# Linear attention block followed by a mixture of attention experts

A Trainium2 kernel in raw Bass, and a series of changes to it. Each change is traced through the code, then its result is given.

The kernel gathers embedding rows, runs a normalized linear attention per tile, ranks the rows by expert, scatters them into per-expert regions, and then runs a causal softmax attention over each tile's routed rows. Each engine has its own program of passes (`run1`, `run2`, `run3`), and within a pass an engine works on several tiles at different shifts, so that a tile moves through the engines like a pipeline. Matmul results go to eight PSUM banks, the scalar and vector engines evacuate them into a small set of reused SBUF buffers, and DMA queues move rows to and from DRAM. All ordering is by hand: each step raises a semaphore in `done`, and `after(eng, step, tile)` awaits the count `tile.t + 1`. In the last phase eight output slots per tile are split between the scalar and Pool engines (`POOL_SLOTS`) and the vector engine (`DVE_SLOTS`), with counts on `o_product`, `o_scaled`, `o_pooled` and `o_added`.

## The inputs

The reference program's inputs, by name, type and shape:

~~~text
x: int32 [64, 128]
L0_tok_token_table: float32 [12500, 128]
L0_tok_op_table: float32 [10, 128]
L0_tok_var_table: float32 [10, 128]
L0_tok_const_table: float32 [10, 128]
L0_tok_struct_table: float32 [10, 128]
L0_tok_special_table: float32 [12460, 128]
L0_attn_W_qkv: float32 [256, 768]
L0_attn_b_qkv: float32 [768]
L0_attn_W_proj: float32 [256, 256]
L0_attn_b_proj: float32 [256]
L0_ffn_sim_matrix: float32 [256, 16]
L0_ffn_gates: float32 [16]
L0_ffn_q_proj: float32 [16, 256, 128]
L0_ffn_k_proj: float32 [16, 256, 128]
L0_ffn_v_proj: float32 [16, 256, 128]
L0_ffn_o_proj: float32 [16, 128, 256]
~~~

## The kernel

This version passes the check below. Parts that the changes do not touch are left out, as marked.

~~~python
from contextlib import ExitStack
import concourse.bass as bass
from concourse import mybir
F32 = mybir.dt.float32
F32R = mybir.dt.float32r
I32 = mybir.dt.int32
U32 = mybir.dt.uint32
ALU = mybir.AluOpType
ACT = mybir.ActivationFunctionType
AX_X = mybir.AxisListType.X
P = 128
LN_EPS = 1e-5
NORM_EPS = 1e-12
DEN_EPS = 1e-6
MASKED = -1.0e30
P1_STEPS = ["ln1_stats", "ln1_moments", "ln2_stats", "ln2_moments", "roots_in", "roots", "centers", "x1_normed", "x1_turned", "x1_T", "x1_lo", "qk_product", "v_product", "qk_negative", "qk_exp", "v_copied",
            "phi", "phi_q_turned", "kv_product", "phi_q_T", "kv_masked", "attn_sums", "attn_den", "attn_z",
            "attn", "h2", "x2_normed", "x2_turned", "x2_T", "logits_product"]
GATE_STEPS = ["gate_scaled", "earlier_rows", "rank_product", "ranks", "position_index"]
P2_STEPS = ["pair_turned", "pair_hi", "pair_lo", "pair_product", "pair_copied"]
DENSE_STEPS = ["dense_stats", "dense_moments", "dense_eps", "dense_root", "dense_x2", "dense_turned", "dense_hi",
               "dense_lo"]
P3_STEPS = ["pair_picked", "first_row", "qkv_sum", "heads_turned", "heads_T", "scores",
            "scores_negmax", "probs", "probs_rsum", "o_weights", "probs_turned", "probs_T", "ao_product",
            "aoT_hi", "aoT_lo", "v_sum", "out_sum"]
class Tile:
    def __init__(self, c, j=None, turns=None):
        self.c, self.j = c, j
        self.p, self.q = c % 2, c % 4
        self.t = c if j is None else j * 4 + c
        self.half = c // 2 if j is None else j * 2 + c // 2
        self.quarter = c // 4 if j is None else j + c // 4
        self.turns, self.eighth = turns, None
        if turns is not None or j is None:
            self.eighth = c // 8 if j is None else turns + c // 8
    def shift(self, k):
        return Tile(self.c + k, self.j, self.turns)
# ... lines 38 to 40 left out
    def inside(self, n):
        return self.j is not None or 0 <= self.c < n
# ... lines 43 to 50 left out
def build(nc, x_turned, embed, W_qkv, b_qkv, W_proj, b_proj, sim_matrix, gates, q_proj, k_proj, v_proj, o_proj, out):
    T, B = x_turned.shape
    C = embed.shape[1]
    CH = C // P
    E = gates.shape[0]
    HD = q_proj.shape[2]
    Y = 3 * HD
    D = 16
    HG = P // D
    G = C // P
    KVW = P + 2
    NUMW = P + HG
    HALF_SCALE = float(HD) ** -0.25
    REGION = (B + 1) * T
    PAIR_TILES = 2 * B + E
    WEIGHTS_FROM, DUMMIES_FROM = 7, 20
    QUAD = 4
    GROUPS = [(t, QUAD) for t in range(0, B - 8, QUAD)] + [(t, 2) for t in range(B - 8, B, 2)]
    N_ROOTS = B + 3
    N_X2, N_RAW = 10, 4
    LAST_STEP = B + 3
    BIAS_LOW = 32
    OSLOT = E // 2
    POOL_SLOTS = (0, 3, 6)
    DVE_SLOTS = [s for s in range(OSLOT) if s not in POOL_SLOTS]
    N_POOLED = 2 * len(POOL_SLOTS) - 2
    assert T == P and HD == P and C == 2 * P and E == 16 and B == 4 * E and PAIR_TILES % 8 == 0
    sorted_x = nc.dram_tensor("sorted_x", [E * REGION + E * P, C], F32, kind="Internal").ap()
    sorted_y = nc.dram_tensor("sorted_y", [PAIR_TILES * P, Y], F32, kind="Internal").ap()
    h2_rows = nc.dram_tensor("h2_rows", [B, T, C], F32, kind="Internal").ap()
    with ExitStack() as ctx:
        def sb(name, shape, dt=F32):
            return ctx.enter_context(nc.sbuf_tensor(name, shape, dt))
        def sem(name):
            return ctx.enter_context(nc.semaphore(name))
# ... lines 86 to 93 left out
        ones_r = sb("ones_r", [P, P], F32R)
        earlier_r = sb("earlier_r", [P, P], F32R)
        ident_r = sb("ident_r", [P, P], F32R)
        causal_r = sb("causal_r", [P, P], F32R)
        zeros = sb("zeros", [P, C])
        minus_half = sb("minus_half", [P, E])
        eps = sb("eps", [P, 3])
        expert_no = sb("expert_no", [P, E])
        region_start = sb("region_start", [P, E])
        tile_no = sb("tile_no", [P, 2])
        tile_row = sb("tile_row", [P, 2])
        waiter = sb("waiter", [P, 8])
        bias = sb("bias", [P, 3 * C], F32R)
# ... lines 107 to 179 left out
        pair_now = [sb(f"pair_now{q}", [P, 2], U32) for q in range(4)]
        w_attn_s = [w[:, :, :].rearrange("p e c -> p (e c)")[:, 0:CH * 3 * C].rearrange("p (c n) -> p c n", c=CH)
                    for w in wo]
        x1T_s = [w[:, :, :].rearrange("p c t -> p (c t)") for w in split[0]]
        headsT = x1T[:, :].rearrange("p (a t) -> p a t", a=2)
        pr = attn[:, P:2 * P]
        prT = pqT[:, 0, :]
        acc_v = [[x1, x2[-1]], [qk_e[:, 0:C], qk_e[:, C:2 * C]]]
        acc_p = [x2T, qk_neg[:, 0:C]]
        wide = [b.rearrange("p (b e) -> p b e", e=E) for b in (
            h4[:, :, :].rearrange("p q c -> p (q c)"), row_x[:, :, :].rearrange("p q c -> p (q c)"),
            y_flat[:, 0:B * E], w_attn[:, :, :].rearrange("p c n -> p (c n)")[:, 0:B * E])]
        gates_shifted = wide[0]
# ... lines 193 to 200 left out
        banks = [ctx.enter_context(nc.psum_tensor(f"bank{b}", [P, 512], F32)) for b in range(8)]
# ... lines 202 to 252 left out
        h2_loaded = sems("h2_loaded", 2)
        stored = sems("stored", 2)
        o_product = sem("o_product")
        o_scaled = sem("o_scaled")
        o_pooled = sem("o_pooled")
        o_added = sem("o_added")
        N_CONSTS = 15
        def quad_done(eng, step, g):
            if g >= 0:
                eng.wait_ge(done[step], g + 1)
        def group_at(last):
            for g, (first, n) in enumerate(GROUPS):
                if first + n - 1 == last:
                    return g
            return None
        def group_of(t):
            return next(g for g, (first, n) in enumerate(GROUPS) if first <= t < first + n)
        def groups_ended(t):
            return sum(first + n - 1 <= t for first, n in GROUPS)
        def scatters_at(step):
            tiles = []
            for first, n in GROUPS:
                at = first + n + 3
                late = first + n > B - 12
                tiles += [t for t in range(first, first + n)
                          if step == at + ((t - first) * n // QUAD // 2 if late else t - first)]
            return tiles
# ... lines 280 to 283 left out
        def over_experts(t, n):
            return t.unsqueeze(2).broadcast_to([P, n, E])
        def weights_at(i):
            n = i - WEIGHTS_FROM
            return [n] if 0 <= n < 3 * E else []
# ... lines 289 to 293 left out
        def after(eng, step, tile):
            if tile.exists:
                eng.wait_ge(done[step] if isinstance(step, str) else step, tile.t + 1)
        def landed_half(eng, by_parity, tile, dmas=1):
            if tile.exists:
                eng.wait_ge(by_parity[tile.p], tile.half * (16 * dmas) + 16 * dmas)
# ... lines 300 to 307 left out
        def scaled_done(eng, tile, s, part=1):
            if tile.exists:
                eng.wait_ge(o_scaled, tile.t * 2 * len(POOL_SLOTS) + 2 * POOL_SLOTS.index(s) + part + 1)
        def pooled_done(eng, tile, s):
            if tile.exists:
                eng.wait_ge(o_pooled, tile.t * N_POOLED + max(2 * POOL_SLOTS.index(s), 1))
        def o_bank(tile, s):
            return ps_o[(tile.t * OSLOT + s) % len(ps_o)]
# ... lines 316 to 321 left out
        def run1(eng, step):
            for c in range(-7, LAST_STEP + 1):
                step(Tile(c))
# ... lines 325 to 327 left out
        def run3(eng, step):
            for c in range(-4, B + 1):
                step(Tile(c))
# ... lines 331 to 368 left out
        def weight_lo(dve, n):
            dve.wait_ge(weights_hi, n + 1)
            dve.tensor_tensor(quarter_of((wq[1], wo[1]), n), like(n), quarter_of((wq[0], wo[0]), n).bitcast(F32),
                              ALU.subtract).then_inc(weights_lo, 1)
# ... lines 373 to 381 left out
            def step1(i):
                if 0 <= i.c - DUMMIES_FROM < E:
                    n = i.c - DUMMIES_FROM
                    if n == 0:
                        sp.wait_ge(consts_ready, N_CONSTS)
                    sp.dma_start(sorted_x[E * REGION + n * P:E * REGION + (n + 1) * P, :], zeros[:, :]
                                 ).then_inc(dummies_zeroed, 16)
                for n in weights_at(i.c):
                    load_weight(sp, n)
                tile = i.shift(2)
                if tile.inside(B):
                    after(sp, "h2", tile)
                    sp.dma_start(h2_rows[tile.t], h2[tile.p][:, :]).then_inc(h2_stored[tile.p], 16)
# ... lines 395 to 448 left out
            def step3(i):
                tile = i.shift(1)
                if tile.inside(B):
                    added_done(sp, tile.shift(-2), DVE_SLOTS[0], 0)
                    sp.dma_start(row_x[:, tile.p, :], h2_rows[tile.t]).then_inc(h2_loaded[tile.p], 16)
                tile = i.shift(-1)
                if tile.inside(B):
                    after(sp, "out_sum", tile)
                    sp.dma_start(out[tile.t], row_x[:, 2 + tile.p, :]).then_inc(stored[tile.p], 16)
# ... lines 458 to 461 left out
        def _(pool):
            def offsets(index):
                return bass.IndirectOffsetOnAxis(ap=index, axis=0)
            def gather_rows(tile):
                if tile.inside(B):
                    pool.indirect_dma_start(out=h[tile.c % 8], out_offset=None, in_=embed,
                                            in_offset=offsets(ids[:, tile.c:tile.c + 1])
                                            ).then_inc(rows_gathered[tile.q], 16)
            pool.memset(bias_raw, 0.0).then_inc(bias_cleared, 1)
            pool.memset(ident[:, :], 0.0).then_inc(ident_ready, 1)
            pool.memset(moments[:, :, :, :], 1.0).then_inc(moments_set, 1)
            pool.wait_ge(ident_ready, 1)
            pool.affine_select(out=ident[:, :], in_=ident[:, :], compare_op=ALU.not_equal, fill=1.0, base=0,
# ... lines 475 to 478 left out
            pool.memset(earlier, 1.0).then_inc(consts_base, 1)
            pool.memset(ones[:, :], 1.0).then_inc(consts_ready, 1)
            pool.memset(minus_half[:, :], -0.5).then_inc(consts_ready, 1)
            pool.wait_ge(ids_loaded, 16)
            gather_rows(Tile(0))
            pool.memset(zeros[:, :], 0.0).then_inc(consts_ready, 1)
            pool.memset(vx[:, :, :], 1.0).then_inc(consts_ready, 1)
            pool.memset(eps[:, 0:2], LN_EPS).then_inc(consts_ready, 1)
            pool.memset(eps[:, 2:3], NORM_EPS).then_inc(consts_ready, 1)
            pool.memset(before_rows[:, :, :].bitcast(F32), 0.0).then_inc(consts_ready, 1)
            pool.iota(expert_no[:, :], pattern=[[1, E]], base=0, channel_multiplier=0,
                      allow_small_or_imprecise_dtypes=True).then_inc(consts_ready, 1)
            pool.iota(tile_no[:, :], pattern=[[P, 2]], base=0, channel_multiplier=1,
                      allow_small_or_imprecise_dtypes=True).then_inc(consts_ready, 1)
            pool.iota(tile_row[:, :], pattern=[[P * P, 2]], base=0, channel_multiplier=P,
                      allow_small_or_imprecise_dtypes=True).then_inc(consts_ready, 1)
            pool.iota(region_start[:, :], pattern=[[REGION, E]], base=0, channel_multiplier=0,
                      allow_small_or_imprecise_dtypes=True).then_inc(consts_ready, 1)
            pool.wait_ge(consts_base, 4)
            pool.affine_select(out=causal, in_=causal, compare_op=ALU.is_ge, fill=MASKED, base=0,
                               pattern=[[-1, P]], channel_multiplier=1).then_inc(consts_ready, 1)
            pool.affine_select(out=earlier, in_=earlier, compare_op=ALU.is_ge, fill=0.0, base=-1,
                               pattern=[[1, P]], channel_multiplier=-1).then_inc(consts_ready, 1)
            hm = head_mask[:, :].rearrange("p (h d) -> p h d", d=D)
            pool.affine_select(out=hm, in_=hm, compare_op=ALU.is_ge, fill=0.0, base=0,
                               pattern=[[-D, HG], [0, D]], channel_multiplier=1).then_inc(consts_base, 1)
            pool.affine_select(out=head_of_row[:, :], in_=head_of_row[:, :], compare_op=ALU.is_ge, fill=0.0,
                               base=0, pattern=[[-D, HG]], channel_multiplier=1).then_inc(consts_base, 1)
            pool.wait_ge(consts_base, 6)
            pool.affine_select(out=hm, in_=hm, compare_op=ALU.is_ge, fill=0.0, base=D - 1,
                               pattern=[[D, HG], [0, D]], channel_multiplier=-1).then_inc(consts_ready, 1)
            pool.affine_select(out=head_of_row[:, :], in_=head_of_row[:, :], compare_op=ALU.is_ge, fill=0.0,
                               base=D - 1, pattern=[[D, HG]], channel_multiplier=-1).then_inc(consts_ready, 1)
            pool.wait_ge(consts_ready, N_CONSTS)
            waits_taken = [0]
            def take_wait():
# ... lines 515 to 518 left out
            def step1(i):
                row = i.c + 4
                if 0 <= row < N_ROOTS:
                    pool.wait_ge(done["roots_in"], row + 1)
                    pool.tensor_tensor(roots[:, row, :], roots_in[:, row, :], minus_half[:, 0:3], ALU.pow
                                       ).then_inc(done["roots"], 1)
                if i.c == -1:
                    pool.wait_ge(setup_v, 4)
                    pool.tensor_tensor(sim_inv[:, :], sim_norm[:, :], minus_half[:, :], ALU.pow
                                       ).then_inc(setup_p, 1)
                for t in first_gathers.get(i.c, (i.c + 7,) if i.c >= -2 else ()):
                    gather_rows(Tile(t))
                for t in scatters_at(i.c):
                    quad_done(pool, "position_index", group_of(t))
                    for n in range(2):
                        if n and len(scatters_at(i.c)) == 1 and i.shift(2).inside(B):
                            after(pool, "h2", i.shift(2))
                        pool.indirect_dma_start(out=sorted_x, out_offset=offsets(position_u[:, t, n:n + 1]),
                                                in_=x2[t % N_X2], in_offset=None
                                                ).then_inc(scattered[t % N_X2], 16)
            run1(pool, step1)
            def sorted_way():
                rows = pair_in_x[:, :, :].rearrange("p b n -> p (b n)")
                term, total = [pqT[:, g, :] for g in range(2)], kvm[:, 0, 0:2 * B]
                count = 0
                for e in range(1, E):
                    if e > 2:
                        pool.wait_ge(pairs_placed, count - 1)
                    pool.tensor_scalar(term[e % 2], rows, float(e * REGION), y_step[:, e:e + 1],
                                       ALU.is_ge, ALU.mult).then_inc(pairs_placed, 1)
                    pool.wait_ge(pairs_placed, count + 1)
                    pool.tensor_tensor(total, rows if e == 1 else total, term[e % 2], ALU.add
                                       ).then_inc(pairs_placed, 1)
                    count += 2
                pool.wait_ge(pairs_placed, count)
                pool.tensor_copy(pair_at[:, :, :].rearrange("p b n -> p (b n)"), total).then_inc(pairs_placed, 1)
                pool.wait_ge(pairs_placed, count + 1)
            def dense_way():
                def token_tile(t, first):
# ... lines 558 to 563 left out
                every_tile(pool, token_tile)
                pool.memset(pair_w[:, :, 0], 1.0).then_inc(pairs_placed, 1)
                pool.memset(pair_w[:, :, 1], 0.0).then_inc(pairs_placed, 1)
                for n in range(2):
                    pool.iota(pair_at[:, :, n], pattern=[[T, B]], base=0, channel_multiplier=1,
                              allow_small_or_imprecise_dtypes=True).then_inc(pairs_placed, 1)
                pool.wait_ge(pairs_placed, 4)
            branch(pool, sorted_way, dense_way)
            pool.wait_ge(y_ready, 1)
# ... lines 573 to 587 left out
            def step3(i):
                tile = i.shift(4)
                if tile.inside(B):
                    pool.tensor_copy(pair_now[tile.q][:, :],
                                     pair_at[:, bass.ds(tile.t, 1), :].rearrange("p o n -> p (o n)")
                                     ).then_inc(done["pair_picked"], 1)
                    after(pool, "pair_picked", tile)
                    after(pool, "qkv_sum", tile.shift(-2))
                    take_wait()
                    for n in range(2):
                        pool.indirect_dma_start(out=row_y[:, 2 * tile.p + n, :], out_offset=None, in_=sorted_y,
                                                in_offset=offsets(pair_now[tile.q][:, n:n + 1])
                                                ).then_inc(pairs_gathered[tile.p], 16)
                if i.inside(B):
                    for s in POOL_SLOTS:
                        add_part(i, s)
            run3(pool, step3)
        @block.scalar
        def _(act):
            act.dma_start(w_attn[:, :, :], W_qkv.rearrange("(c p) n -> p c n", p=P)).then_inc(attn_loaded, 16)
            act.wait_ge(inputs_loaded, 64)
            act.activation(gate_bias[:, :], gate_tmp[:, :], ACT.Exp, scale=-1.0).then_inc(setup_a, 1)
            act.copy(bias[:, :], bias_raw).then_inc(setup_a, 1)
            act.wait_ge(attn_loaded, 16)
            act.copy(w_attn_s[0], w_attn[:, :, :]).then_inc(setup_a, 1)
            act.wait_ge(consts_ready, N_CONSTS)
            act.copy(earlier_r[:, :], earlier)
            act.copy(ident_r[:, :], ident[:, :])
            act.copy(causal_r[:, :], causal)
            act.copy(ones_r[:, :], ones[:, :]).then_inc(setup_a, 1)
            def step1(i):
                tile = i.shift(3)
                if tile.inside(B):
                    after(act, "qk_product", tile)
                    act.activation(qk_neg[:, :], ps_qk[:, :], ACT.Relu, scale=-1.0
                                   ).then_inc(done["qk_negative"], 1)
                    after(act, "qk_negative", tile)
                    after(act, "phi", tile.shift(-1))
                    act.activation(qk_e[:, :], qk_neg[:, :], ACT.Exp, scale=-1.0).then_inc(done["qk_exp"], 1)
                tile = i.shift(4)
                if tile.inside(B):
                    t = tile.c
                    after(act, "x1_turned", tile.shift(-1))
                    after(act, "centers", tile)
                    act.activation(x1[:, :], h[t % 8], ACT.Identity, scale=roots[:, t, 0:1],
                                   bias=centers[:, t, 0:1]).then_inc(done["x1_normed"], 1)
                tile = i.shift(1)
                if tile.inside(B):
                    t = tile.c
                    scatter_done(act, t - N_X2)
                    after(act, "centers", tile.shift(3))
                    act.activation(x2[t % N_X2], h2[tile.p][:, :], ACT.Identity, scale=roots[:, t + 3, 1:2],
                                   bias=centers[:, t + 3, 1:2]).then_inc(done["x2_normed"], 1)
                tile = i.shift(3)
                if tile.inside(B):
                    after(act, "v_product", tile)
                    after(act, "kv_product", tile.shift(-1))
                    act.copy(vx[:, :, 0:P], ps_v[:, 0:C].rearrange("p (g n) -> p g n", g=G)
                             ).then_inc(done["v_copied"], 1)
                tile = i.shift(4)
                if tile.inside(B):
                    after(act, "x1_turned", tile)
                    after(act, "v_product", tile.shift(-1))
                    act.copy(x1T_s[0], ps_x1[:, 0:C]).then_inc(done["x1_T"], 1)
                tile = i.shift(3)
                if tile.inside(B):
                    after(act, "phi_q_turned", tile)
                    after(act, "attn_sums", tile.shift(-1))
                    act.copy(pqT[:, :, :].rearrange("p g t -> p (g t)"), ps_pq[:, 0:C]
                             ).then_inc(done["phi_q_T"], 1)
                tile = i.shift(1)
                if tile.inside(B):
                    after(act, "x2_turned", tile)
                    after(act, "logits_product", tile.shift(-1))
                    act.copy(x2T[:, :], ps_x2[:, 0:C]).then_inc(done["x2_T"], 1)
                for n in weights_at(i.c):
                    weight_hi(act, n)
            run1(act, step1)
            fill_regions(act, 1)
            def sorted_way():
                act.wait_ge(weights_v, 3)
                act.activation(gates_open[:, :], gap[:, :], ACT.Exp).then_inc(weights_a, 1)
                def step2(i):
                    tile = i.shift(2)
                    if tile.inside(PAIR_TILES):
                        after(act, "pair_product", tile.shift(-4))
                        after(act, "pair_turned", tile)
                        act.copy(split[tile.q][0][:, :, :].rearrange("p c t -> p (c t)"),
                                 ps_turn[tile.p][:, 0:C]).then_inc(done["pair_hi"], 1)
                    if i.inside(PAIR_TILES) and i.p:
                        y_landed(act, i.shift(-8))
                        after(act, "pair_copied", i.shift(-1))
                        after(act, "pair_product", i)
                        act.copy(y_buf[i.c % 8 // 4][:, i.q, :], ps_y[i.q][:, 0:Y]
                                 ).then_inc(done["pair_copied"], 1)
                    if o_weight_at(i) is not None:
                        weight_hi(act, o_weight_at(i))
                run2(act, step2)
            def dense_way():
                act.wait_ge(weights_v, 2)
                act.activation(gates_shifted, gates_shifted, ACT.Exp).then_inc(weights_a, 1)
                for e in range(E):
                    weight_hi(act, 3 * E + e)
# ... lines 691 to 695 left out
            branch(act, sorted_way, dense_way)
            def scale_slot(tile, s):
                k = POOL_SLOTS.index(s)
                if k == 0:
                    after(act, "o_weights", tile)
                    added_done(act, tile.shift(-1), DVE_SLOTS[0], 1)
                pooled_done(act, tile.shift(-1), s)
                product_done(act, tile, s)
                part, ps = o_part[k], o_bank(tile, s)
                for j in range(2):
                    e = 2 * s + j
                    act.mul(part[:, j, :], ps[:, j * C:(j + 1) * C], rwo[tile.p][:, e:e + 1]).then_inc(o_scaled, 1)
            def step3(i):
                if i.inside(B):
                    scale_slot(i, POOL_SLOTS[0])
                tile = i.shift(1)
                if tile.inside(B):
                    after(act, "scores_negmax", tile)
                    act.activation(pr[:, :], ps_score, ACT.Exp, bias=sneg[:, 0:1], accum_out=psumm[:, 0:1]
                                   ).then_inc(done["probs"], 1)
                    after(act, "probs_turned", tile)
                    act.copy(prT[:, :], ps_prob).then_inc(done["probs_T"], 1)
                if tile.shift(1).inside(B):
                    after(act, "heads_turned", tile.shift(1))
                    act.mul(headsT[:, :, :].rearrange("p a t -> p (a t)"), ps_heads, HALF_SCALE
                            ).then_inc(done["heads_T"], 1)
                tile = i.shift(3)
                if tile.inside(B):
                    landed_half(act, pairs_gathered, tile, dmas=2)
                    act.mul(qkv[tile.q][:, :], row_y[:, 2 * tile.p, :],
                            pair_w[:, bass.ds(tile.t, 1), 0:1].rearrange("p o n -> p (o n)")
                            ).then_inc(done["first_row"], 1)
                if i.inside(B):
                    scale_slot(i, POOL_SLOTS[1])
                tile = i.shift(1)
                if tile.inside(B):
                    product_done(act, tile.shift(-2), OSLOT - 1)
                    after(act, "ao_product", tile)
                    act.copy(aoT[tile.p][0], ps_ao).then_inc(done["aoT_hi"], 1)
                    added_done(act, tile.shift(-2), DVE_SLOTS[-1])
                    after(act, "probs_rsum", tile)
                    act.mul(rwo[tile.p][:, :], routing[:, bass.ds(tile.t, 1), :].rearrange("p o e -> p (o e)"),
                            psumm[:, 1:2]).then_inc(done["o_weights"], 1)
                if i.inside(B):
                    scale_slot(i, POOL_SLOTS[2])
            run3(act, step3)
        @block.vector
        def _(dve):
# ... lines 744 to 752 left out
            def gates_formed():
                dve.tensor_scalar(gate_tmp[:, :], gate_bias[:, :], 1.0, None, ALU.add).then_inc(setup_own, 1)
                dve.wait_ge(setup_own, 1)
                dve.reciprocal(gate_bias[:, :], gate_tmp[:, :]).then_inc(setup_own, 1)
                dve.wait_ge(setup_t, 1)
                dve.tensor_scalar(sim_norm[:, :], ps_gate[:, 0:E], NORM_EPS, None, ALU.add).then_inc(setup_v, 1)
            def gate_columns_scaled():
                dve.wait_ge(setup_p, 1)
                dve.scalar_tensor_tensor(simn[:, :, :], sim[:, :, :], float(C) ** -0.5,
                                         sim_inv[:, :].unsqueeze(1).broadcast_to([P, CH, E]), ALU.mult, ALU.mult
                                         ).then_inc(setup_v, 1)
            def row_stats(tile, slot):
                rows_landed(dve, tile.c)
                dve.bn_stats(stats[:, 2 * slot, :], h[tile.c % 8]).then_inc(done["ln1_stats"], 1)
            dve.wait_ge(inputs_loaded, 64)
            dve.tensor_tensor(sim_sq[:, :, :], sim[:, :, :], sim[:, :, :], ALU.mult).then_inc(setup_v, 1)
            dve.wait_ge(moments_set, 1)
            gate_at = {}
            def gate_count(what):
                gate_at[what] = gate_at["all"] = gate_at.get("all", 0) + 1
                return 1
            def gate_wait(what):
                dve.wait_ge(gate_own, gate_at[what])
# ... lines 776 to 827 left out
            def rows_placed(g):
# ... lines 829 to 839 left out
                dve.tensor_reduce(pair_in_x[:, tiles, 0], picked[:, 0, 0:n, :], AX_X, ALU.add)
                gate_wait("place_two")
                dve.tensor_reduce(pair_in_x[:, tiles, 1], picked[:, 1, 0:n, :], AX_X, ALU.add
                                  ).then_inc(gate_own, gate_count("position"))
                gate_wait("position")
                dve.tensor_copy(position_u[:, tiles, :], pair_in_x[:, tiles, :]).then_inc(done["position_index"], 1)
            def step1(i):
                x1_tile, attn_tile, phi_tile, ln1_tile, stats_tile = [i.shift(n) for n in (4, 2, 3, 5, 6)]
                row = i.c + 4
                if 0 <= row < N_ROOTS:
                    dve.wait_ge(done["roots"], row + 1)
                    dve.scalar_tensor_tensor(centers[:, row, :], moments[:, row, :, 0], -1.0, roots[:, row, 0:2],
                                             ALU.mult, ALU.mult).then_inc(done["centers"], 1)
                if i.c == -4:
                    bias_split()
                    dve.wait_ge(consts_ready, N_CONSTS)
                    row_stats(Tile(1), 0)
                    gates_formed()
                if i.c == 0:
                    gate_columns_scaled()
                for n in weights_at(i.c - 1):
                    weight_lo(dve, n)
                if phi_tile.inside(B):
                    after(dve, "kv_product", phi_tile.shift(-1))
                    after(dve, "qk_exp", phi_tile)
                    dve.scalar_tensor_tensor(phi[:, :], ps_qk[:, :], 0.0, qk_e[:, :], ALU.max, ALU.add
                                             ).then_inc(done["phi"], 1)
                if attn_tile.inside(B):
                    after(dve, "attn_sums", attn_tile)
                    dve.tensor_scalar(den[:, :, :], ps_sums[:, :, P:NUMW], DEN_EPS, None, ALU.add
                                      ).then_inc(done["attn_den"], 1)
                if attn_tile.inside(B):
                    after(dve, "attn_den", attn_tile)
                    dve.reciprocal(zden[:, :, :], den[:, :, :]).then_inc(done["attn_z"], 1)
                if attn_tile.inside(B):
                    after(dve, "attn_z", attn_tile)
                    dve.tensor_tensor(attn[:, :].rearrange("p (g h d) -> p g h d", g=G, d=D),
                                      ps_sums[:, :, 0:P].rearrange("p g (h d) -> p g h d", d=D),
                                      zden[:, :, :].unsqueeze(3).broadcast_to([P, G, HG, D]), ALU.mult
                                      ).then_inc(done["attn"], 1)
                if x1_tile.inside(B):
                    after(dve, "x1_T", x1_tile)
                    dve.tensor_tensor(x1T_s[1], ps_x1[:, 0:C], x1T_s[0].bitcast(F32), ALU.subtract
                                      ).then_inc(done["x1_lo"], 1)
                if ln1_tile.inside(B):
                    after(dve, "ln1_stats", ln1_tile)
                    dve.bn_aggr(moments[:, ln1_tile.c, 0, :], stats[:, 2 * i.p, :]).then_inc(done["ln1_moments"], 1)
                if attn_tile.inside(B):
                    landed_half(dve, h2_stored, attn_tile.shift(-2))
                    after(dve, "x2_normed", attn_tile.shift(-2))
                    after(dve, "attn", attn_tile)
                    dve.tensor_tensor(h2[attn_tile.p][:, :], h[attn_tile.c % 8], attn[:, :], ALU.add
                                      ).then_inc(done["h2"], 1)
                if phi_tile.inside(B):
                    after(dve, "attn_sums", phi_tile.shift(-1))
                    after(dve, "kv_product", phi_tile)
                    dve.tensor_tensor(kvm[:, :, 0:P], ps_kv[:, :, 0:P],
                                      head_mask[:, :].unsqueeze(1).broadcast_to([P, G, P]), ALU.mult)
                    dve.tensor_tensor(kvm[:, :, P:NUMW], ps_kv[:, :, P:P + 1].broadcast_to([P, G, HG]),
                                      head_of_row[:, :].unsqueeze(1).broadcast_to([P, G, HG]), ALU.mult
                                      ).then_inc(done["kv_masked"], 1)
                if attn_tile.inside(B):
                    after(dve, "h2", attn_tile)
                    dve.bn_stats(stats[:, 2 * i.p + 1, :], h2[attn_tile.p][:, :]).then_inc(done["ln2_stats"], 1)
                    after(dve, "ln2_stats", attn_tile)
                    dve.bn_aggr(moments[:, attn_tile.c + 3, 1, :], stats[:, 2 * i.p + 1, :]
                                ).then_inc(done["ln2_moments"], 1)
                row = i.c + 5
                if 0 <= row < N_ROOTS:
                    after(dve, "ln1_moments", Tile(min(row, B - 1)))
                    after(dve, "ln2_moments", attn_tile)
                    dve.tensor_scalar(roots_in[:, row, 0:2], moments[:, row, :, 1], LN_EPS, None, ALU.add)
                    dve.tensor_scalar(roots_in[:, row, 2:3], moments[:, row, 1, 1:2], LN_EPS * NORM_EPS / C, None,
# ... lines 913 to 969 left out
            def sorted_way():
                one, two = top[:, :, 0], top[:, :, 1]
                dve.tensor_copy(top_two_f[:, :, :], top_at[:, :, 0:2]).then_inc(weights_v, 1)
                dve.tensor_scalar(pair_w[:, :, :], top[:, :, 0:2], 0.0, None, ALU.max).then_inc(weights_v, 1)
                dve.wait_ge(weights_v, 2)
                dve.tensor_tensor(gap[:, :], pair_w[:, :, 1], pair_w[:, :, 0], ALU.subtract).then_inc(weights_v, 1)
# ... lines 976 to 1007 left out
            def dense_way():
# ... lines 1009 to 1036 left out
                def token_tile(t, first):
# ... lines 1038 to 1040 left out
                    dve.wait_ge(dense_loaded, t * 16 + 16)
                    dve.bn_stats(stats[:, 0, :], row_x[:, 1, :]).then_inc(done["dense_stats"], 1)
                    dve.wait_ge(done["dense_stats"], t + 1)
                    dve.tensor_copy(tab_tmp[:, 0:1], ones[:, 0:1])
                    dve.bn_aggr(moments[:, 0, 0, :], stats[:, 0, :]).then_inc(done["dense_moments"], 1)
                    dve.wait_ge(done["dense_root"], t + 1)
                    dve.tensor_scalar(row_x[:, 0, :], row_x[:, 1, :], moments[:, 0, 0, 0:1], roots[:, 0, 0:1],
                                      ALU.subtract, ALU.mult).then_inc(done["dense_x2"], 1)
                    dve.tensor_copy(rwo[0][:, :], now)
                    dve.wait_ge(done["dense_hi"], t + 1)
# ... lines 1051 to 1067 left out
            def add_slot(tile, s):
                k = DVE_SLOTS.index(s)
                acc = acc_v[tile.p]
                if k == 0:
                    landed_half(dve, h2_loaded, tile)
                product_done(dve, tile, s)
                for j in range(2):
                    if k:
                        added_done(dve, tile, DVE_SLOTS[k - 1], j)
                    elif j:
                        scaled_done(dve, tile, POOL_SLOTS[0], 0)
                    src, weight = o_bank(tile, s)[:, j * C:(j + 1) * C], rwo[tile.p][:, 2 * s + j:2 * s + j + 1]
                    base = acc[j] if k else (row_x[:, tile.p, :], o_part[0][:, 0, :])[j]
                    dve.scalar_tensor_tensor(acc[j][:, :], src, weight, base[:, :], ALU.mult, ALU.add
                                             ).then_inc(o_added, 1)
            def step3(i):
# ... lines 1084 to 1094 left out
                if tile.inside(B):
                    after(dve, "probs", tile)
                    after(dve, "o_weights", tile.shift(-1))
                    dve.reciprocal(psumm[:, 1:2], psumm[:, 0:1]).then_inc(done["probs_rsum"], 1)
                if last.inside(B):
                    after(dve, "v_sum", last)
# ... lines 1101 to 1109 left out
                    dve.tensor_tensor(aoT[tile.p][1], ps_ao, aoT[tile.p][0].bitcast(F32), ALU.subtract
                                      ).then_inc(done["aoT_lo"], 1)
                tile = i.shift(2)
                if tile.inside(B):
                    after(dve, "probs", tile.shift(-1))
                    after(dve, "scores", tile)
                    dve.tensor_reduce(sneg[:, :], ps_score, AX_X, ALU.max, negate=True
                                      ).then_inc(done["scores_negmax"], 1)
                if i.inside(B):
                    add_slot(i, DVE_SLOTS[3])
                tile = i.shift(3)
                if tile.inside(B):
                    after(dve, "first_row", tile)
                    dve.scalar_tensor_tensor(qkv[tile.q][:, :], row_y[:, 2 * tile.p + 1, :],
                                             pair_w[:, bass.ds(tile.t, 1), 1:2].rearrange("p o n -> p (o n)"),
                                             qkv[tile.q][:, :], ALU.mult, ALU.add).then_inc(done["qkv_sum"], 1)
                if i.inside(B):
                    add_slot(i, DVE_SLOTS[4])
            run3(dve, step3)
        @block.tensor
        def _(pe):
# ... lines 1131 to 1137 left out
            def turn(ps, *pieces):
                for n, piece in enumerate(pieces):
                    last = pe.transpose(ps[:, n * P:(n + 1) * P], piece, ident[:, :])
                return last
            def halves(t):
                return [t[:, c * P:(c + 1) * P] for c in range(2)]
            pe.wait_ge(consts_ready, N_CONSTS)
            pe.wait_ge(setup_v, 1)
            for c in range(CH):
# ... lines 1147 to 1157 left out
            def step1(i):
# ... lines 1159 to 1167 left out
                if tile.inside(B):
# ... lines 1169 to 1172 left out
                    for g in range(G):
                        last = pe.matmul(ps_sums[:, g, :], pqT[:, g, :], kvm[:, g, :], start=True, stop=True)
                    last.then_inc(done["attn_sums"], 1)
                if i.inside(B):
                    g = group_of(i.c)
# ... lines 1178 to 1188 left out
                if tile.inside(B):
                    after(pe, "x1_lo", tile.shift(-1))
                    after(pe, "x1_normed", tile)
                    turn(ps_x1, *halves(x1)).then_inc(done["x1_turned"], 1)
                tile = i.shift(3)
                if tile.inside(B):
# ... lines 1195 to 1224 left out
            pe.wait_ge(done["v_copied"], B)
            pe.matmul(ps_count, ones_r[:, :], before_rows[:, GROUPS[-1][1], :], start=True, stop=True).then_inc(table_t, 1)
            pe.wait_ge(table_v, 1)
            pe.transpose(ps_qk[0:1, 0:P], third_max[:, :], ident[:, :]).then_inc(table_t, 1)
# ... lines 1229 to 1284 left out
            def step3(i):
                def slots(*numbers):
                    if i.inside(B):
                        for s in numbers:
                            o_slot(i, s)
                slots(0, 1, 2)
                tile = i.shift(1)
                if tile.inside(B):
                    after(pe, "aoT_lo", tile.shift(-1))
                    after(pe, "probs", tile)
                    turn(ps_prob, pr[:, :]).then_inc(done["probs_turned"], 1)
                tile = i.shift(2)
                if tile.inside(B):
                    after(pe, "probs", tile.shift(-1))
                    after(pe, "heads_T", tile.shift(-1))
                    after(pe, "qkv_sum", tile)
                    turn(ps_heads, *halves(qkv[tile.q])).then_inc(done["heads_turned"], 1)
                slots(3)
                tile = i.shift(1)
                if tile.inside(B):
                    after(pe, "aoT_lo", tile.shift(-1))
                    after(pe, "probs_T", tile)
                    pe.matmul(ps_ao, qkv[tile.q][:, 2 * HD:3 * HD], prT[:, :], start=True, stop=True
                              ).then_inc(done["ao_product"], 1)
                slots(4)
                tile = i.shift(2)
                if tile.inside(B):
                    after(pe, "probs", tile.shift(-1))
                    after(pe, "heads_T", tile)
                    pe.matmul(ps_score, headsT[:, 0, :], headsT[:, 1, :], start=True, stop=False)
                    pe.matmul(ps_score, ident_r[:, :], causal_r[:, :], start=False, stop=True
                              ).then_inc(done["scores"], 1)
                slots(5, 6, 7)
            run3(pe, step3)
_TABLES = ["L0_tok_op_table", "L0_tok_var_table", "L0_tok_const_table", "L0_tok_struct_table",
           "L0_tok_special_table"]
_INS = ["x_turned", "embed_table", "L0_attn_W_qkv", "L0_attn_b_qkv", "L0_attn_W_proj",
        "L0_attn_b_proj", "L0_ffn_sim_matrix", "L0_ffn_gates", "L0_ffn_q_proj", "L0_ffn_k_proj",
        "L0_ffn_v_proj", "L0_ffn_o_proj"]
def kernel(**inputs):
# ... lines 1325 to 1334 left out
    for name in _INS:
        a = _np.ascontiguousarray(laid_out[name])
        arrays[f"in_{name}"] = a
        args.append(nc.dram_tensor(f"in_{name}", a.shape, _mybir.dt.from_np(a.dtype), kind="ExternalInput").ap())
    b, t = inputs["x"].shape
    c = 2 * inputs["L0_tok_token_table"].shape[1]
    args.append(nc.dram_tensor("out_h", (b, t, c), _mybir.dt.float32, kind="ExternalOutput").ap())
# ... lines 1342 to 1345 left out
~~~

## The check

Each version is built for the chip and then run in the instruction-level simulator with its race detector on. The run must end, and the outputs must be finite and agree with the reference within bounds. A version can fail by a data race (a PSUM bank conflict among them), a semaphore race, a deadlock, NaN or inf, wrong values, a read of memory that it has not written, or a refusal by the build. The simulator fills memory that was never written with NaN and refuses most reads of bytes that still belong to an earlier tile.

## Change 1, to the kernel above

~~~diff
--- before.py
+++ after.py
@@ -21,7 +21,7 @@
 DENSE_STEPS = ["dense_stats", "dense_moments", "dense_eps", "dense_root", "dense_x2", "dense_turned", "dense_hi",
                "dense_lo"]
 P3_STEPS = ["pair_picked", "first_row", "qkv_sum", "heads_turned", "heads_T", "scores",
-            "scores_negmax", "probs", "probs_rsum", "o_weights", "probs_turned", "probs_T", "ao_product",
+            "scores_masked", "scores_negmax", "probs", "probs_rsum", "o_weights", "probs_turned", "probs_T", "ao_product",
             "aoT_hi", "aoT_lo", "v_sum", "out_sum"]
 class Tile:
     def __init__(self, c, j=None, turns=None):
@@ -183,6 +183,7 @@
         x1T_s = [w[:, :, :].rearrange("p c t -> p (c t)") for w in split[0]]
         headsT = x1T[:, :].rearrange("p (a t) -> p a t", a=2)
         pr = attn[:, P:2 * P]
+        score = attn[:, 0:P]
         prT = pqT[:, 0, :]
         acc_v = [[x1, x2[-1]], [qk_e[:, 0:C], qk_e[:, C:2 * C]]]
         acc_p = [x2T, qk_neg[:, 0:C]]
@@ -706,13 +707,14 @@
                     e = 2 * s + j
                     act.mul(part[:, j, :], ps[:, j * C:(j + 1) * C], rwo[tile.p][:, e:e + 1]).then_inc(o_scaled, 1)
             def step3(i):
+                tile = i.shift(1)
+                if tile.inside(B):
+                    after(act, "scores_negmax", tile)
+                    act.activation(pr[:, :], score, ACT.Exp, bias=sneg[:, 0:1], accum_out=psumm[:, 0:1]
+                                   ).then_inc(done["probs"], 1)
                 if i.inside(B):
                     scale_slot(i, POOL_SLOTS[0])
-                tile = i.shift(1)
-                if tile.inside(B):
-                    after(act, "scores_negmax", tile)
-                    act.activation(pr[:, :], ps_score, ACT.Exp, bias=sneg[:, 0:1], accum_out=psumm[:, 0:1]
-                                   ).then_inc(done["probs"], 1)
+                if tile.inside(B):
                     after(act, "probs_turned", tile)
                     act.copy(prT[:, :], ps_prob).then_inc(done["probs_T"], 1)
                 if tile.shift(1).inside(B):
@@ -1113,7 +1115,10 @@
                 if tile.inside(B):
                     after(dve, "probs", tile.shift(-1))
                     after(dve, "scores", tile)
-                    dve.tensor_reduce(sneg[:, :], ps_score, AX_X, ALU.max, negate=True
+                    dve.tensor_tensor(score, ps_score, causal_r[:, :].bitcast(F32), ALU.add
+                                      ).then_inc(done["scores_masked"], 1)
+                    after(dve, "scores_masked", tile)
+                    dve.tensor_reduce(sneg[:, :], score, AX_X, ALU.max, negate=True
                                       ).then_inc(done["scores_negmax"], 1)
                 if i.inside(B):
                     add_slot(i, DVE_SLOTS[3])
@@ -1295,24 +1300,21 @@
                     turn(ps_prob, pr[:, :]).then_inc(done["probs_turned"], 1)
                 tile = i.shift(2)
                 if tile.inside(B):
-                    after(pe, "probs", tile.shift(-1))
+                    after(pe, "scores_masked", tile.shift(-1))
                     after(pe, "heads_T", tile.shift(-1))
                     after(pe, "qkv_sum", tile)
                     turn(ps_heads, *halves(qkv[tile.q])).then_inc(done["heads_turned"], 1)
-                slots(3)
+                slots(3, 4)
                 tile = i.shift(1)
                 if tile.inside(B):
                     after(pe, "aoT_lo", tile.shift(-1))
                     after(pe, "probs_T", tile)
                     pe.matmul(ps_ao, qkv[tile.q][:, 2 * HD:3 * HD], prT[:, :], start=True, stop=True
                               ).then_inc(done["ao_product"], 1)
-                slots(4)
                 tile = i.shift(2)
                 if tile.inside(B):
-                    after(pe, "probs", tile.shift(-1))
                     after(pe, "heads_T", tile)
-                    pe.matmul(ps_score, headsT[:, 0, :], headsT[:, 1, :], start=True, stop=False)
-                    pe.matmul(ps_score, ident_r[:, :], causal_r[:, :], start=False, stop=True
+                    pe.matmul(ps_score, headsT[:, 0, :], headsT[:, 1, :], start=True, stop=True
                               ).then_inc(done["scores"], 1)
                 slots(5, 6, 7)
             run3(pe, step3)
~~~

The change adds the causal mask on the vector engine, writing masked scores to `score` in `attn` instead of accumulating the mask in `ps_score`, and reorders `step3` on the scalar and tensor engines. Two things are to be checked: whether `score` and `ps_score` are each overwritten only after their last readers finish, and whether `scale_slot`, `slots(3, 4)` and `probs` wait on one another without a cycle.

`score` is `attn[:, 0:P]`, beside `pr` in the other half. The vector engine writes it for tile i+2 in pass i, behind `after(dve, "probs", tile.shift(-1))`, so the exponential of tile i+1 has read it; the reduction reads it behind `scores_masked`. `ps_score` has one reader, the masking add. The tensor engine writes it for tile i+2 after its wait, earlier in the same pass, on `scores_masked` for tile i+1. Both overwrites follow the last reader.

`probs` for tile i+1 heads the scalar pass i and awaits `scores_negmax` for i+1, issued by the vector engine in pass i-1. `scale_slot` for slot 0 then needs slot 0's product, which `slots(0, 1, 2)` issues before the tensor engine's own wait on `probs`; its other waits name tile i-1 or the scalar engine's earlier `o_weights`. `slots(3, 4)` keeps the order 0 to 7 and stands ahead of the wait on `probs_T`, and `aoT_lo` for tile i was already awaited in that pass. Each of these waits is met by an earlier pass, or by a step that its engine issues before it waits on the waiting engine's later work, so no cycle forms among them.

Verdict: it passes the check.

Result: the version passed the check.

## Change 2, on top of change 1

~~~diff
--- before.py
+++ after.py
@@ -97,7 +97,7 @@
         causal_r = sb("causal_r", [P, P], F32R)
         zeros = sb("zeros", [P, C])
         minus_half = sb("minus_half", [P, E])
-        eps = sb("eps", [P, 3])
+        eps = sb("eps", [P, 4])
         expert_no = sb("expert_no", [P, E])
         region_start = sb("region_start", [P, E])
         tile_no = sb("tile_no", [P, 2])
@@ -257,7 +257,7 @@
         o_scaled = sem("o_scaled")
         o_pooled = sem("o_pooled")
         o_added = sem("o_added")
-        N_CONSTS = 15
+        N_CONSTS = 16
         def quad_done(eng, step, g):
             if g >= 0:
                 eng.wait_ge(done[step], g + 1)
@@ -486,6 +486,7 @@
             pool.memset(vx[:, :, :], 1.0).then_inc(consts_ready, 1)
             pool.memset(eps[:, 0:2], LN_EPS).then_inc(consts_ready, 1)
             pool.memset(eps[:, 2:3], NORM_EPS).then_inc(consts_ready, 1)
+            pool.memset(eps[:, 3:4], DEN_EPS).then_inc(consts_ready, 1)
             pool.memset(before_rows[:, :, :].bitcast(F32), 0.0).then_inc(consts_ready, 1)
             pool.iota(expert_no[:, :], pattern=[[1, E]], base=0, channel_multiplier=0,
                       allow_small_or_imprecise_dtypes=True).then_inc(consts_ready, 1)
@@ -616,7 +617,14 @@
             act.copy(ident_r[:, :], ident[:, :])
             act.copy(causal_r[:, :], causal)
             act.copy(ones_r[:, :], ones[:, :]).then_inc(setup_a, 1)
+            def denominators(tile):
+                after(act, "attn_sums", tile)
+                after(act, "attn_z", tile.shift(-1))
+                act.activation(den[:, :, :], ps_sums[:, :, P:NUMW], ACT.Identity, bias=eps[:, 3:4]
+                               ).then_inc(done["attn_den"], 1)
             def step1(i):
+                if i.shift(2).inside(B):
+                    denominators(i.shift(2))
                 tile = i.shift(3)
                 if tile.inside(B):
                     after(act, "qk_product", tile)
@@ -845,6 +853,27 @@
                                   ).then_inc(gate_own, gate_count("position"))
                 gate_wait("position")
                 dve.tensor_copy(position_u[:, tiles, :], pair_in_x[:, tiles, :]).then_inc(done["position_index"], 1)
+            def attention_inverses(tile):
+                after(dve, "attn_den", tile)
+                dve.reciprocal(zden[:, :, :], den[:, :, :]).then_inc(done["attn_z"], 1)
+            def attention_formed(tile):
+                after(dve, "attn_z", tile)
+                dve.tensor_tensor(attn[:, :].rearrange("p (g h d) -> p g h d", g=G, d=D),
+                                  ps_sums[:, :, 0:P].rearrange("p g (h d) -> p g h d", d=D),
+                                  zden[:, :, :].unsqueeze(3).broadcast_to([P, G, HG, D]), ALU.mult
+                                  ).then_inc(done["attn"], 1)
+            def residual_added(tile):
+                landed_half(dve, h2_stored, tile.shift(-2))
+                after(dve, "x2_normed", tile.shift(-2))
+                after(dve, "attn", tile)
+                dve.tensor_tensor(h2[tile.p][:, :], h[tile.c % 8], attn[:, :], ALU.add).then_inc(done["h2"], 1)
+            def second_stats(tile):
+                after(dve, "h2", tile)
+                dve.bn_stats(stats[:, 2 * tile.p + 1, :], h2[tile.p][:, :]).then_inc(done["ln2_stats"], 1)
+            def second_moments(tile):
+                after(dve, "ln2_stats", tile)
+                dve.bn_aggr(moments[:, tile.c + 3, 1, :], stats[:, 2 * tile.p + 1, :]
+                            ).then_inc(done["ln2_moments"], 1)
             def step1(i):
                 x1_tile, attn_tile, phi_tile, ln1_tile, stats_tile = [i.shift(n) for n in (4, 2, 3, 5, 6)]
                 row = i.c + 4
@@ -859,8 +888,6 @@
                     gates_formed()
                 if i.c == 0:
                     gate_columns_scaled()
-                for n in weights_at(i.c - 1):
-                    weight_lo(dve, n)
                 if phi_tile.inside(B):
                     after(dve, "kv_product", phi_tile.shift(-1))
                     after(dve, "qk_exp", phi_tile)
@@ -886,26 +913,23 @@
                 if ln1_tile.inside(B):
                     after(dve, "ln1_stats", ln1_tile)
                     dve.bn_aggr(moments[:, ln1_tile.c, 0, :], stats[:, 2 * i.p, :]).then_inc(done["ln1_moments"], 1)
-                if attn_tile.inside(B):
-                    landed_half(dve, h2_stored, attn_tile.shift(-2))
-                    after(dve, "x2_normed", attn_tile.shift(-2))
-                    after(dve, "attn", attn_tile)
-                    dve.tensor_tensor(h2[attn_tile.p][:, :], h[attn_tile.c % 8], attn[:, :], ALU.add
-                                      ).then_inc(done["h2"], 1)
                 if phi_tile.inside(B):
                     after(dve, "attn_sums", phi_tile.shift(-1))
                     after(dve, "kv_product", phi_tile)
                     dve.tensor_tensor(kvm[:, :, 0:P], ps_kv[:, :, 0:P],
                                       head_mask[:, :].unsqueeze(1).broadcast_to([P, G, P]), ALU.mult)
+                if attn_tile.inside(B):
+                    residual_added(attn_tile)
+                if phi_tile.inside(B):
                     dve.tensor_tensor(kvm[:, :, P:NUMW], ps_kv[:, :, P:P + 1].broadcast_to([P, G, HG]),
                                       head_of_row[:, :].unsqueeze(1).broadcast_to([P, G, HG]), ALU.mult
                                       ).then_inc(done["kv_masked"], 1)
                 if attn_tile.inside(B):
-                    after(dve, "h2", attn_tile)
-                    dve.bn_stats(stats[:, 2 * i.p + 1, :], h2[attn_tile.p][:, :]).then_inc(done["ln2_stats"], 1)
-                    after(dve, "ln2_stats", attn_tile)
-                    dve.bn_aggr(moments[:, attn_tile.c + 3, 1, :], stats[:, 2 * i.p + 1, :]
-                                ).then_inc(done["ln2_moments"], 1)
+                    second_stats(attn_tile)
+                for n in weights_at(i.c - 1):
+                    weight_lo(dve, n)
+                if attn_tile.inside(B):
+                    second_moments(attn_tile)
                 row = i.c + 5
                 if 0 <= row < N_ROOTS:
                     after(dve, "ln1_moments", Tile(min(row, B - 1)))
~~~

The change adds `denominators` on the scalar engine with a `DEN_EPS` column in `eps`, defines helpers for the attention steps, and reorders the vector engine's `step1`. Two things are to be checked: whether `residual_added`, placed between the two `kvm` writes, keeps every wait it needs, and whether `den` is written, and `done["attn_den"]` raised, exactly once per tile.

`residual_added` carries the three waits of the block it replaces: `h2_stored` and `x2_normed` for the tile two back, which free `h2[tile.p]`, and `attn` for its own tile. The `kvm` writes on either side touch neither `h2`, `h` nor `attn`, and `kv_masked` is still raised by the second of them. That place holds.

`denominators` writes `den` on the scalar engine and raises `attn_den`. The vector engine's `dve.tensor_scalar(den[:, :, :], ...)` is still in `step1` and raises it too; `attention_inverses` and `attention_formed` are never called. So each tile has two writers and two raises, while the reciprocal awaits `tile.t + 1`. For the first tile the scalar engine's raise alone meets count 1 while the vector engine's own write of `den` is in flight. For t ≥ 1 the earlier tiles have given 2t ≥ t + 1, so the wait holds nothing back.

The reciprocal thus reads `den` with no wait that covers the `tensor_scalar` just ahead of it. The Trainium skill's VectorE page says that queue order does not make such a read safe.

Verdict: it fails with a data race.

Result: the version failed with a data race.

~~~text
RaceCondition: Single-core race (core 0)
READ(den) without proper synchronization with prior op WRITE(den) which is DVE instruction #29, but this READ is only synchronized with DVE instructions through #25.
Prior Instruction I-8883 : DVE TensorScalarPtr wait:S[attn_sums]>=1 out=[dt.float32@den_set:[[16, 128], [1, 16]]] in=[dt.float32@bank5_set+128:[[512, 128], [136, 2], [1, 8]], 0.000001] op0=AluOpType.add reverse0=False op1=AluOpType.bypass reverse1=False apply_transpose=False is_tensor_scalar_addr=False is_scalar_tensor_tensor=False is_tensor_tensor_scan=False negate_second_output=False  update:S[attn_den]++1
Current Instruction I-8885 : DVE Reciprocal wait:S[attn_den]>=1 out=[dt.float32@zden_set:[[16, 128], [1, 16]]] in=[dt.float32@den_set:[[16, 128], [1, 16]]]  update:S[attn_z]++1
~~~

## Change 3, to the kernel above

~~~diff
--- before.py
+++ after.py
@@ -526,7 +526,7 @@
                     pool.wait_ge(setup_v, 4)
                     pool.tensor_tensor(sim_inv[:, :], sim_norm[:, :], minus_half[:, :], ALU.pow
                                        ).then_inc(setup_p, 1)
-                for t in first_gathers.get(i.c, (i.c + 7,) if i.c >= -2 else ()):
+                for t in first_gathers.get(i.c, (i.c + 8,) if i.c >= -2 else ()):
                     gather_rows(Tile(t))
                 for t in scatters_at(i.c):
                     quad_done(pool, "position_index", group_of(t))
@@ -539,8 +539,10 @@
             run1(pool, step1)
             def sorted_way():
                 rows = pair_in_x[:, :, :].rearrange("p b n -> p (b n)")
+                pool.tensor_copy(rows, position_u[:, :, :].rearrange("p b n -> p (b n)")).then_inc(pairs_placed, 1)
+                pool.wait_ge(pairs_placed, 1)
                 term, total = [pqT[:, g, :] for g in range(2)], kvm[:, 0, 0:2 * B]
-                count = 0
+                count = 1
                 for e in range(1, E):
                     if e > 2:
                         pool.wait_ge(pairs_placed, count - 1)
@@ -616,6 +618,13 @@
             act.copy(causal_r[:, :], causal)
             act.copy(ones_r[:, :], ones[:, :]).then_inc(setup_a, 1)
             def step1(i):
+                tile = i.shift(4)
+                if tile.inside(B):
+                    t = tile.c
+                    after(act, "x1_turned", tile.shift(-1))
+                    after(act, "centers", tile)
+                    act.activation(x1[:, :], h[t % 8], ACT.Identity, scale=roots[:, t, 0:1],
+                                   bias=centers[:, t, 0:1]).then_inc(done["x1_normed"], 1)
                 tile = i.shift(3)
                 if tile.inside(B):
                     after(act, "qk_product", tile)
~~~

The change issues row gathers for `i.c + 8`, refills `pair_in_x` from `position_u` in `sorted_way`, and places an `x1_normed` block at the head of the scalar engine's `step1`. Two things are to be checked: whether `gather_rows` fetches every tile once into an `h` slot whose readers have finished, and whether `done["x1_normed"]` rises exactly once per tile.

A gather for tile i.c + 8 lands in `h[i.c % 8]`, the slot of tile i.c. The Pool engine first awaits `roots_in` for row i.c + 4, which the vector engine issues in pass i.c - 1, after the residual add of tile i.c in pass i.c - 2. The slot's readers are done. `first_gathers` is unchanged, though, so the first trip that takes the default fetches one tile further, and the tile it used to fetch, 5 or higher, is skipped. That is a fault, but a later one than what follows.

The scalar engine's `step1` now holds the `x1_normed` block twice: at its head and, unchanged, before `x2_normed`. Both write all of `x1` for tile i.c + 4, and both raise `done["x1_normed"]`, two raises per tile. The second copy awaits `x1_turned` of the tile before and `centers` of its own tile, both already met by the first copy. Neither wait covers the first copy's completion.

In pass -4, for tile 0, the two writes of `x1` follow each other with no ordering between them. For t ≥ 1 the doubled count also lets `turn(ps_x1, *halves(x1))` start before `x1` is rewritten.

Verdict: it fails with a data race.

Result: the version failed with a data race.

~~~text
RaceCondition: Single-core race (core 0)
WRITE(x1) without proper synchronization with prior op WRITE(x1) which is Activation instruction #9, but this WRITE is only synchronized with Activation instructions through #4.
Prior Instruction I-4433 : ACT Activation wait:S[centers]>=1 out=[dt.float32@x1_set:[[256, 128], [1, 256]]] in=[dt.float32@h4_set:[[1024, 128], [1, 256]], dt.float32@centers_set:[[134, 128], [1, 1]], dt.float32@roots_set:[[201, 128], [1, 1]], 0] func=ActivationFunctionType.Identity  update:S[x1_normed]++1
Current Instruction I-4435 : ACT Activation wait:S[centers]>=1 out=[dt.float32@x1_set:[[256, 128], [1, 256]]] in=[dt.float32@h4_set:[[1024, 128], [1, 256]], dt.float32@centers_set:[[134, 128], [1, 1]], dt.float32@roots_set:[[201, 128], [1, 1]], 0] func=ActivationFunctionType.Identity  update:S[x1_normed]++1
~~~
